# A change to a kernel

A Trainium2 kernel in raw Bass. Each change is traced through the code before it is run; then its result is given, and at the end why.

## The inputs

From the reference program:

~~~python
kernel_name = 'mk_seq_postln_d1_jaxref_r4_cc93b3'
_drawn_inputs = setup_inputs
def setup_inputs(seed: int=0):
    np.random.seed(seed)
    _w = jnp.asarray
    def _L0_attn_setup():
        import jax, jax.numpy as jnp
        import numpy as np
        FILTER_ORDER = 64
        def _pos_embedding(seq_len, dim):
            position = jnp.arange(seq_len, dtype=jnp.float32)[:, None]
            div_term = jnp.exp(jnp.arange(0, dim, 2, dtype=jnp.float32) * (-jnp.log(10000.0) / dim))
            ang = position * div_term
            pe = jnp.zeros((seq_len, dim), dtype=jnp.float32)
            pe = pe.at[:, 0::2].set(jnp.sin(ang))
            pe = pe.at[:, 1::2].set(jnp.cos(ang))
            return pe
        key = jax.random.key(seed)
        k1, k2, k3 = jax.random.split(key, 3)
        B, L, D = (4, 1024, 256)
        x = jax.random.normal(k1, (B, L, D), dtype=jnp.float32)
        W1 = jax.random.normal(k2, (FILTER_ORDER, D), dtype=jnp.float32) * (1.0 / np.sqrt(FILTER_ORDER))
        b1 = jnp.zeros((D,), dtype=jnp.float32)
        W2 = jax.random.normal(k3, (D, D), dtype=jnp.float32) * (1.0 / np.sqrt(D))
        b2 = jnp.zeros((D,), dtype=jnp.float32)
        return {'x': x, 'W1': W1, 'b1': b1, 'W2': W2, 'b2': b2}
    _L0_attn_in = _L0_attn_setup()
    def _L0_ffn_setup():
        import jax, jax.numpy as jnp
        import numpy as np
        NUM_EXPERTS = 8
        TOP_K = 2
        CAPACITY_FACTOR = 1.25
        key = jax.random.key(seed)
        ks = jax.random.split(key, 5)
        B, S, D, H, E = (4, 512, 256, 512, NUM_EXPERTS)
        scale = 0.02
        return {'x': jax.random.normal(ks[0], (B, S, D), dtype=jnp.float32), 'gate_w': jax.random.normal(ks[1], (E, D), dtype=jnp.float32) * scale, 'gate_proj_w': jax.random.normal(ks[2], (E, H, D), dtype=jnp.float32) * scale, 'up_proj_w': jax.random.normal(ks[3], (E, H, D), dtype=jnp.float32) * scale, 'down_proj_w': jax.random.normal(ks[4], (E, D, H), dtype=jnp.float32) * scale}
    _L0_ffn_in = _L0_ffn_setup()
    _d = {'L0_attn_x': _L0_attn_in['x'], 'L0_attn_W1': _L0_attn_in['W1'], 'L0_attn_b1': _L0_attn_in['b1'], 'L0_attn_W2': _L0_attn_in['W2'], 'L0_attn_b2': _L0_attn_in['b2'], 'L0_ffn_gate_w': _L0_ffn_in['gate_w'], 'L0_ffn_gate_proj_w': _L0_ffn_in['gate_proj_w'], 'L0_ffn_up_proj_w': _L0_ffn_in['up_proj_w'], 'L0_ffn_down_proj_w': _L0_ffn_in['down_proj_w']}
    _x0 = _d['L0_attn_x']
    _d['L0_attn_x'] = jax.random.normal(jax.random.fold_in(jax.random.key(seed), 1), (2, 2048, 256), dtype=_x0.dtype)
    del _x0
    return _d
def setup_inputs(seed=0):
    import zlib
    import numpy as np
    out = dict(_drawn_inputs(seed))
    spreads = {'L0_attn_b1': (0.0, 0.1), 'L0_attn_b2': (0.0, 0.1)}
    factors = {'L0_ffn_gate_w': 4.017,
     'L0_ffn_gate_proj_w': 3.601,
     'L0_ffn_up_proj_w': 3.581,
     'L0_ffn_down_proj_w': 3.575}
    for name, (base, spread) in spreads.items():
        noise = np.random.default_rng([zlib.crc32(name.encode()), seed]).standard_normal(out[name].shape)
        drawn = base * np.exp(spread * noise) if base else spread * noise
        out[name] = jnp.asarray(drawn.astype(out[name].dtype))
    for name, factor in factors.items():
        out[name] = (out[name] * factor).astype(out[name].dtype)
    return out
~~~

## The kernel

This version passes the check below. Parts that the changes do not touch are left out, as marked.

~~~python
from contextlib import ExitStack
import numpy as np
import concourse.bass as bass
from concourse import mybir
P = 128
B, L, D = 2, 2048, 256
T = B * L
NI = T // P
NB = NI // B
FO = 64
N1, N2 = L // P, P
GD = P // N1
LG = 8
LOADS = D // GD // LG
FILLS = D // GD // 2
CH = 32
NCH = D // CH
E, H, K = 8, 512, 2
CAP = int(1.25 * T / E)
RT = CAP // P
HALF = CAP // 2
ROWS = E * CAP
YS = 8
ZR = 4
DC, HC = D // P, H // P
WPART = DC * H
WSCALE = 16.0
EPS = 1e-5
OUT_OF_RANGE = 32768.0
F32 = mybir.dt.float32
F16 = mybir.dt.float16
U32 = mybir.dt.uint32
ALU = mybir.AluOpType
ACT = mybir.ActivationFunctionType
X = mybir.AxisListType.X
def constants():
# ... lines 37 to 48 left out
    across = np.zeros((GD, N1, N1, 2, GD))
# ... lines 50 to 54 left out
    forward, inverse = np.zeros((N1, P, 3, P)), np.zeros((N1, P, 3, P))
# ... lines 56 to 67 left out
    back = np.zeros((4, N1, 2, 2, N1, 4, 2))
# ... lines 69 to 71 left out
            back[q, :, 1, h, :, q, h] = -np.sin(th).T
    c["back"] = back.reshape(P, 2 * P).astype(f)
    c["ident"] = np.eye(P, dtype=f)
    c["below"] = np.triu(np.ones((P, P)), 1).astype(f)
    rows = np.zeros((P, K * E * NB + E + E))
    mask = np.ones((K * E, NB))
    mask[:, 0] = 0
    rows[:, 0:K * E * NB] = mask.reshape(-1)
    rows[:, K * E * NB:K * E * NB + E] = np.arange(E) * CAP - 1
    rows[:, K * E * NB + E:] = E - np.arange(E)
    c["rows"] = rows.astype(f)
    return c
def build(nc, xT, W1, b1, W2, b2, gateT, experts, posT, across, forward, inverse, back, ident, below, rows, out):
    fil_dram = nc.dram_tensor("fil_dram", (D, L), F32, kind="Internal").ap()
    xg_dram = [nc.dram_tensor(f"xg{k}_dram", (ROWS, D), F32, kind="Internal").ap() for k in range(K)]
    y_dram = [nc.dram_tensor(f"y{k}_dram", (ROWS, D), F32, kind="Internal").ap() for k in range(K)]
    ctx = ExitStack()
    with ctx:
        def sem(name):
            return ctx.enter_context(nc.semaphore(name))
        def sb(stack, name, shape, dt=F32):
            return stack.enter_context(nc.sbuf_tensor(name, shape, dt))
        xn = sb(ctx, "xn", [P, NI, D])
        c_ident = sb(ctx, "c_ident", [P, P])
        c_below = sb(ctx, "c_below", [P, P])
        c_rows = sb(ctx, "c_rows", [P, K * E * NB + 2 * E])
        c_ones = sb(ctx, "c_ones", [P, P])
        c_gate = sb(ctx, "c_gate", [P, DC, E])
# ... lines 100 to 141 left out
        yg = [sb(moe, f"yg{s}", [P, D]) for s in range(YS)]
        run = ExitStack()
        wst = [sb(run, f"wst{s}", [P, WPART]) for s in range(2)]
        xg = [sb(run, f"xg{s}", [P, RT, D]) for s in range(2)]
        xth = [sb(run, f"xth{s}", [P, DC, CAP], F16) for s in range(2)]
        xtl = [sb(run, f"xtl{s}", [P, DC, CAP], F16) for s in range(2)]
        ah = [sb(run, f"ah{s}", [P, HC, CAP], F16) for s in range(2)]
        al = [sb(run, f"al{s}", [P, HC, CAP], F16) for s in range(2)]
        s32 = [sb(run, f"s32_{s}", [P, HALF]) for s in range(2)]
        a32 = [sb(run, f"a32_{s}", [P, HALF]) for s in range(2)]
        ysb = [sb(run, f"ysb{s}", [P, RT, D]) for s in range(2)]
        run.close()
        fin = [sb(moe, f"fin{u}", [P, YS, D]) for u in range(2)]
        moe.close()
        ps = ctx.enter_context(nc.psum_tensor("ps", [P, 8, 512], F32))
        in_filter, in_across, in_back, in_const = (sem(n) for n in ("in_filter", "in_across", "in_back", "in_const"))
        in_ring = [sem(f"in_ring{s}") for s in range(2)]
        in_mats = [sem(f"in_mats{s}") for s in range(4)]
        fil_stored = [sem(f"fil_stored{c}") for c in range(DC)]
        zero_stored = sem("zero_stored")
        put_done = [sem(f"put_done{k}") for k in range(K)]
        in_xg = [sem(f"in_xg{s}") for s in range(2)]
        in_w = [sem(f"in_w{s}") for s in range(2)]
        y_stored = [sem(f"y_stored{s}") for s in range(2)]
        in_yg = [sem(f"in_yg{s}") for s in range(YS)]
# ... lines 167 to 174 left out
        cols_turned, xts_done, logits_full, normed, gsum_full = (sem(n) for n in ("cols_turned", "xts_done", "logits_full", "normed", "gsum_full"))
        r_step, e_ready, e_done, tot_ready, base_full, idx_ready, gate_done = (sem(n) for n in (
            "r_step", "e_ready", "e_done", "tot_ready", "base_full", "idx_ready", "gate_done"))
        xt_full, xth_done, xtl_done = sem("xt_full"), sem("xth_done"), sem("xtl_done")
        wh_done, wl_done = sem("wh_done"), sem("wl_done")
        gu_full, s_done, a_done, ah_done, al_done = (sem(n) for n in ("gu_full", "s_done", "a_done", "ah_done", "al_done"))
        y_full, y_done = sem("y_full"), sem("y_done")
        yg_used = sem("yg_used")
        fin_step, fin_sq, fin_scale, fin_done = (sem(n) for n in ("fin_step", "fin_sq", "fin_scale", "fin_done"))
        XT_PER = (RT + 1) // 2
        Q_PER = 2 * HC
        TURNED = (4, 5, 7)
        TURNS_AT = {1: (0, 1), 3: (2,)}
        src_x = xT.rearrange("b (s g p) (n m) -> b s (p n) g m", s=LOADS, g=LG, n=N1)
        src_f = fil_dram.rearrange("(s g p) (n m) -> s (p n) g m", s=LOADS, g=LG, n=N1)
        xg_v = [t.rearrange("(n j p) d -> n p j d", j=RT, p=P) for t in xg_dram]
# ... lines 191 to 193 left out
        def x1_columns(t, j4, s):
            return t[:, :, bass.ds(8 * GD * j4 + s * 2 * GD, 2 * GD)].rearrange("p k (g d) -> p k g d", g=2)
        block = ctx.enter_context(nc.Block())
        @block.sync
        def _(sp):
            for dst, src in ((w1[:, :], W1), (bias[:, 0, :], b1), (pos[:, :], posT), (w2[:, :, :], W2), (bias[:, 1, :], b2)):
                sp.dma_start(dst, src).then_inc(in_filter, 16)
            sp.dma_start(c_across[:, :], across).then_inc(in_across, 16)
            def load_ring(m, l2, s, src):
                sp.wait_ge(x1_full, 4 * (LOADS * m + 2 * l2 + s) + 4)
                sp.dma_start(ring[s][:, :, :], src[2 * l2 + s]).then_inc(in_ring[s], 16)
            def load_mats(s, k, both=True):
                sp.dma_start(matf[s].rearrange("p m h c -> p (m h c)"), forward[k]).then_inc(in_mats[s], 16)
                if both:
                    sp.dma_start(mati[s].rearrange("p m c -> p (m c)"), inverse[k]).then_inc(in_mats[s], 16)
# ... lines 209 to 217 left out
            with sp.Fori(1, N1 // 4) as k4:
                for s in range(4):
                    sp.wait_ge(fwd_full, 4 * k4 + s - 3)
                    load_mats(s, 4 * k4 + s, both=False)
            for s in range(4):
                sp.wait_ge(fwd_full, N1 + s - 3)
                load_mats(s, s)
            for s in range(2):
                load_ring(2, 0, s, src_x[1])
            with sp.Fori(1, N1 // 4) as k4:
                for s in range(4):
                    sp.wait_ge(z_full, 4 * k4 + s - 3)
                    load_mats(s, 4 * k4 + s)
            for s in range(2):
                load_ring(2, 1, s, src_x[1])
            with sp.Fori(0, N1 // 4) as k4:
                for s in range(4):
                    sp.wait_ge(z_full, N1 + 4 * k4 + s - 3)
                    load_mats(s, 4 * k4 + s)
            def load_rows(s, k, e):
                n = k * E + e
                sp.wait_ge(xt_full, XT_PER * (n + 1))
                sp.dma_start(xg[s][:, :, :], xg_v[k][e]).then_inc(in_xg[s], 16)
            def load_weights(e, parity):
                for j in range(3):
                    s = (3 * parity + j) % 2
                    sp.wait_ge(wl_done, 3 * e + j + 1)
                    sp.dma_start(wst[s][:, :], experts[e, :, j * WPART:(j + 1) * WPART]).then_inc(in_w[s], 16)
            def store_y(s, k, e):
                n = k * E + e
                sp.wait_ge(y_done, 2 + RT * (n + 1))
                sp.dma_start(y_v[k][e], ysb[s][:, :, :]).then_inc(y_stored[s], 16)
            sp.wait_ge(gate_done, 1)
            load_weights(0, 0)
            sp.wait_ge(put_done[0], 16 * NI)
            load_rows(0, 0, 0)
            load_rows(1, 0, 1)
            load_rows(0, 0, 2)
            load_weights(1, 1)
            with sp.Fori(0, (E - 4) // 2) as e2:
                e = 2 * e2 + 1
                for s in (1, 0):
                    load_rows(s, 0, e + (1 - s) + 2)
                    load_weights(e + (1 - s) + 1, 1 - s)
                    store_y(1 - s, 0, e + (1 - s) - 1)
            load_rows(1, 0, E - 1)
            load_weights(E - 2, 0)
            store_y(0, 0, E - 4)
            sp.wait_ge(put_done[1], 16 * NI)
            load_rows(0, 1, 0)
            load_weights(E - 1, 1)
            store_y(1, 0, E - 3)
            load_rows(1, 1, 1)
            store_y(0, 0, E - 2)
            load_rows(0, 1, 2)
            store_y(1, 0, E - 1)
            with sp.Fori(0, (E - 4) // 2) as e2:
                e = 2 * e2 + 1
                for s in (1, 0):
                    load_rows(s, 1, e + (1 - s) + 2)
                    store_y(1 - s, 1, e + (1 - s) - 1)
            load_rows(1, 1, E - 1)
            for e in range(E - 4, E):
                store_y(e % 2, 1, e)
            for b in range(B):
                with sp.Fori(0, NB // 4) as g:
                    sp.wait_ge(fin_done, 2 * YS + b * NB + 4 * (g + 1))
                    sp.dma_start(out_v[b, :, bass.ds(4 * g, 4), :], xn[:, bass.ds(b * NB + 4 * g, 4), :]).then_inc(out_stored, 16)
            sp.wait_ge(out_stored, 16 * (NI // 4))
        @block.gpsimd
        def _(pool):
            nc.gpsimd.memset(zeros[:, :], 0.0).then_inc(zeros_set, 1)
            nc.gpsimd.memset(c_ones[:, :], 1.0).then_inc(zeros_set, 1)
            pool.wait_ge(zeros_set, 2)
            for k in range(K):
                with pool.Fori(0, ROWS // P // ZR) as n:
                    pool.wait_ge(fwd_full, k * N1 + n + 4)
                    pool.dma_start(xg_zero[k][n], zeros[:, :]).then_inc(zero_stored, 16)
            pool.wait_ge(zero_stored, 16 * K * (ROWS // P // ZR))
            for b in range(B):
                pool.wait_ge(normed, NB * (b + 1))
                pool.wait_ge(idx_ready, b + 1)
                for k in range(K):
                    for i in range(b * NB, (b + 1) * NB):
                        nc.gpsimd.indirect_dma_start(
                            xg_dram[k][:, :], bass.IndirectOffsetOnAxis(ap=idx_put[:, k, i:i + 1], axis=0), xn[:, i, :], None,
                            bounds_check=ROWS - 1, oob_is_err=False).then_inc(put_done[k], 16)
            pool.sem_inc(yg_used, YS)
            for k in range(K):
                for s in range(2):
                    pool.wait_ge(y_stored[s], 16 * (E // 2) * (k + 1) + 16)
                for i in range(NI):
                    pool.wait_ge(yg_used, k * NI + i + 1)
                    nc.gpsimd.indirect_dma_start(
                        yg[i % YS][:, :], None, y_dram[k][:, :],
                        bass.IndirectOffsetOnAxis(ap=idx_get[:, k, i:i + 1], axis=0)).then_inc(in_yg[i % YS], 16)
        @block.scalar
        def _(act):
# ... lines 316 to 327 left out
            for n in range(DC * 4):
# ... lines 329 to 331 left out
                if n % 4 == 3:
                    act.wait_ge(f_done, n + 1)
                    act.wait_ge(tap_done, n // 4 + 1)
                    act.dma_start(fil_dram[(n // 4) * P:(n // 4 + 1) * P, :], fT[:, n // 4, :]).then_inc(fil_stored[n // 4], 16)
            act.dma_start(c_back[:, :, :], back.rearrange("p (h m) -> p h m", h=2)).then_inc(in_back, 16)
            for dst, src in ((c_ident[:, :], ident), (c_below[:, :], below), (c_rows[:, :], rows), (c_gate[:, :, :], gateT)):
                act.dma_start(dst, src).then_inc(in_const, 16)
            def keep_x1(m, buf):
                with act.Fori(0, FILLS // 4) as j4:
                    for s in range(4):
                        act.wait_ge(x1_full, 8 + FILLS * m + 4 * j4 + s + 1)
                        nc.scalar.activation(x1_columns(buf[0], j4, s), ps[:, s, :].rearrange("p (g k d) -> p k g d", g=2, d=GD),
                                             ACT.Copy).then_inc(x1h_done, 1)
            zv = z.rearrange("p c k -> p k c")
            def keep_z(b, k, s):
                act.wait_ge(z_full, b * N1 + k + 1)
                nc.scalar.activation(zv[:, bass.ds(2 * k, 2), :], ps[:, 4 + s, :].rearrange("p (r c) -> p r c", r=2),
                                     ACT.Copy).then_inc(z_done, 1)
            def keep_back(b):
                with act.Fori(0, NCH // 2) as c2:
                    for s in range(2):
                        act.wait_ge(back_full, NCH * b + 2 * c2 + s + 1)
                        nc.scalar.activation(xn[:, b * NB:(b + 1) * NB, bass.ds((2 * c2 + s) * CH, CH)],
                                             ps[:, 6 + s, :].rearrange("p (d i) -> p i d", i=NB), ACT.Copy).then_inc(back_kept, 1)
            def keep_turned(b):
                for q in range(NB // 2):
                    n = b * (NB // 2) + q
                    act.wait_ge(cols_turned, n + 1)
                    if n >= 3:
                        act.wait_ge(logits_full, n - 2)
                    nc.scalar.activation(xts[q % 3][:, :, :, :].rearrange("p t c r -> p (t c r)"), ps[:, TURNED[q % 3], :], ACT.Copy).then_inc(xts_done, 1)
            def normalise(lo, hi):
                for i in range(lo, hi):
                    nc.scalar.activation(xn[:, i, :], xn[:, i, :], ACT.Identity, bias=lnt[:, 7, i:i + 1], scale=lnt[:, 6, i:i + 1]).then_inc(normed, 1)
            def deviation(b):
                act.wait_ge(ln_step, 9 * b + 6)
                nc.scalar.activation(lnt[:, 5, b * NB:(b + 1) * NB], lnt[:, 3, b * NB:(b + 1) * NB], ACT.Sqrt).then_inc(sq_done, 1)
            def exps(b):
                act.wait_ge(e_ready, b + 1)
                act.wait_ge(cols_turned, NB // 2 * (b + 1))
                nc.scalar.activation(rt[:, 2, :], rt[:, 1, :], ACT.Exp).then_inc(e_done, 1)
# ... lines 373 to 398 left out
            deviation(1)
            exps(1)
            normalise(NB, 2 * NB)
            def turn_hi(n, s, j):
                w = 2 if 2 * j + 1 < RT else 1
                act.wait_ge(xt_full, 2 * XT_PER + XT_PER * n + j + 1)
                nc.scalar.activation(
                    xth[s][:, :, 2 * j * P:(2 * j + w) * P].rearrange("p c (t r) -> p t c r", t=w),
                    ps[:, 4 + j % 2, 0:w * D].rearrange("p (t c r) -> p t c r", t=w, c=DC), ACT.Copy).then_inc(xth_done, 1)
            def weights_hi(e, parity, j):
                s = (3 * parity + j) % 2
                act.wait_ge(in_w[s], 24 * (e - parity) + 16 * ((3 * parity + j) // 2 + 1))
                nc.scalar.activation(wh[:, bass.ds(e, 1), j * WPART:(j + 1) * WPART],
                                     wst[s][:, :].unsqueeze(1), ACT.Copy, scale=WSCALE).then_inc(wh_done, 1)
            def a_hi(n, s, j):
                act.wait_ge(a_done, 2 + Q_PER * n + j + 1)
                nc.scalar.activation(ah[s][:, j // 2, (j % 2) * HALF:(j % 2 + 1) * HALF], a32[j % 2][:, :],
                                     ACT.Copy).then_inc(ah_done, 1)
            def keep_y(n, s, t):
                if t == 0:
                    act.wait_ge(y_stored[s], 8 * (n - s) + 16)
                act.wait_ge(y_full, RT * n + t + 1)
                nc.scalar.activation(ysb[s][:, t, :], ps[:, 6 + (RT * s + t) % 2, 0:D], ACT.Copy, scale=1.0 / WSCALE).then_inc(y_done, 1)
            def expert(n, s, split=False, turn=True, last_rows=True):
                for j in range(Q_PER):
                    act.wait_ge(gu_full, Q_PER * n + j + 1)
                    act.wait_ge(a_done, Q_PER * n + j + 1)
                    nc.scalar.activation(s32[j % 2][:, :], ps[:, 2 * (j % 2), 0:HALF], ACT.Silu, scale=1.0 / WSCALE).then_inc(s_done, 1)
                    if j:
                        a_hi(n, s, j - 1)
                    if turn and j in TURNS_AT:
                        for t in TURNS_AT[j]:
                            turn_hi(n + 1, 1 - s, t)
                    if last_rows and 2 <= j < 2 + RT:
                        keep_y(n - 1, 1 - s, j - 2)
                    if split and j in (2, 4, 6):
                        weights_hi(n + 1, 1 - s, j // 2 - 1)
                a_hi(n, s, Q_PER - 1)
            for j in range(3):
                weights_hi(0, 0, j)
            for j in range(XT_PER):
                turn_hi(0, 0, j)
            expert(0, 0, split=True, last_rows=False)
            with act.Fori(0, (E - 2) // 2) as n2:
# ... lines 443 to 465 left out
        @block.tensor
        def _(pe):
            pe.sem_inc(x1_full, 8)
            pe.sem_inc(xt_full, 2 * XT_PER)
            mm = nc.tensor.matmul
            pe.wait_ge(in_filter, 80)
            for n in range(DC * 4):
# ... lines 473 to 476 left out
            for n in range(DC * 4):
# ... lines 478 to 480 left out
                for c in range(DC):
                    last = mm(ps[:, 4 + n % 4, :], w2[:, c, (n // 4) * P:(n // 4 + 1) * P],
                              hT[:, c, (n % 4) * 512:(n % 4 + 1) * 512], start=(c == 0), stop=(c == DC - 1))
                last.then_inc(f_full, 1)
            def go_across(m):
                with pe.Fori(0, LOADS // 2) as l2:
                    for s in range(2):
                        pe.wait_ge(in_ring[s], 16 * (LOADS // 2 * m + l2 + 1))
                        for j in range(4):
                            pe.wait_ge(x1_done, FILLS * m + 8 * l2 + 4 * s + j + 1)
                            for g in range(2):
                                last = mm(ps[:, j, g * 256:(g + 1) * 256], ring[s][:, 2 * j + g, :], c_across[:, :],
                                          start=True, stop=True)
                            last.then_inc(x1_full, 1)
# ... lines 495 to 500 left out
                def product(o, terms):
                    for n, (j, xhi, xlo) in enumerate(terms):
                        whi, wlo = matf[ms][:, j, 0, :], matf[ms][:, j, 1, :]
                        mm(o, whi, xhi, start=(n == 0), stop=False)
                        mm(o, whi, xlo, start=False, stop=False)
                        last = mm(o, wlo, xhi, start=False, stop=(n == 1))
                    return last
                product(ps[:, s, 0:D], ((0, reh, rel), (2, imh, iml)))
                product(ps[:, s, D:2 * D], ((1, reh, rel), (0, imh, iml))).then_inc(fwd_full, 1)
            def forward_x(b, k, s, ms):
                pe.wait_ge(prod_done, 2 * (N1 * b + k) + 2)
                forward(1 + b, k, x1b, s, ms)
# ... lines 513 to 521 left out
            def go_back(b):
                with pe.Fori(0, NCH // 2) as c2:
                    for s in range(2):
                        pe.wait_ge(zt_done, NCH * b + 2 * c2 + s + 1)
                        pe.wait_ge(back_kept, NCH * b + 2 * c2 + s + 1)
                        zs = zt[s].rearrange("p (d h i) -> p h d i", h=2, i=NB)
                        for h in range(2):
                            last = mm(ps[:, 6 + s, :], c_back[:, h, :], zs[:, h], start=(h == 0), stop=(h == 1))
                        last.then_inc(back_full, 1)
            def logits(b):
                pe.wait_ge(back_kept, 2 + NCH * (b + 1))
                for q in range(NB // 2 + 2):
                    n = b * (NB // 2) + q
                    if q < NB // 2:
                        if n >= 3:
                            pe.wait_ge(xts_done, n - 2)
                        for s in range(2):
                            for c in range(DC):
                                o = s * D + c * P
                                last = nc.tensor.transpose(ps[:, TURNED[q % 3], o:o + P], xn[:, b * NB + 2 * q + s, c * P:(c + 1) * P], c_ident[:, :])
                        last.then_inc(cols_turned, 1)
                    if q >= 2:
                        pe.wait_ge(xts_done, n - 1)
                        for s in range(2):
                            i = 2 * (q - 2) + s
                            for c in range(DC):
                                last = mm(ps[:, 6, i * E:(i + 1) * E], xts[(q - 2) % 3][:, s, c, :], c_gate[:, c, :],
                                          start=(c == 0), stop=(c == DC - 1), skip_group_check=True)
                        last.then_inc(logits_full, 1)
            def ranks_base(b):
                pe.wait_ge(tot_ready, b + 1)
                last = mm(ps[:, 6, 2 * P:2 * P + K * E], c_below[:, :], tot[:, b, :], start=True, stop=(b == 0), skip_group_check=True)
                if b:
                    last = mm(ps[:, 6, 2 * P:2 * P + K * E], c_ones[:, :], tot[:, 0, :], start=False, stop=True, skip_group_check=True)
                last.then_inc(base_full, 1)
# ... lines 557 to 566 left out
            for b in range(B):
# ... lines 568 to 580 left out
                go_back(b)
                if b == 0:
                    go_across(2)
                    pe.wait_ge(in_const, 64)
                    pe.wait_ge(zeros_set, 2)
                    logits(0)
                    for c in range(DC):
                        last = mm(ps[:, 6, 3 * P:3 * P + E], c_ones[:, :], c_gate[:, c, :], start=(c == 0), stop=(c == DC - 1), skip_group_check=True)
                    last.then_inc(gsum_full, 1)
                else:
                    logits(1)
                    ranks_base(1)
            def turn(n, s, j):
                if j == 0:
                    pe.wait_ge(in_xg[s], 8 * (n - s) + 16)
                if j == 2:
                    pe.wait_ge(xtl_done, XT_PER * n + 1)
                for t in range(2 * j, min(2 * j + 2, RT)):
                    for c in range(DC):
                        o = (t % 2) * D + c * P
                        last = nc.tensor.transpose(ps[:, 4 + j % 2, o:o + P], xg[s][:, t, c * P:(c + 1) * P], c_ident[:, :])
                last.then_inc(xt_full, 1)
            def split_mm(o, whi, wlo, xhi, xlo, start, stop):
                mm(o, whi, xhi, start=start, stop=False)
                mm(o, whi, xlo, start=False, stop=False)
                return mm(o, wlo, xhi, start=False, stop=stop)
            def wslice(w, e, off, width):
                return w[:, bass.ds(e, 1), off:off + width].rearrange("p a c -> p (a c)")
            def down(n, e, s, t):
                pe.wait_ge(y_done, RT * n + t + 1)
                if t == 0:
                    pe.wait_ge(al_done, 2 + Q_PER * (n + 1))
                    pe.wait_ge(wl_done, 2 + 3 * (e + 1))
                for c in range(HC):
                    off = 2 * WPART + c * D
                    last = split_mm(ps[:, 6 + (RT * s + t) % 2, 0:D], ah[s][:, c, t * P:(t + 1) * P], al[s][:, c, t * P:(t + 1) * P],
                                    wslice(wh, e, off, D), wslice(wl, e, off, D), c == 0, c == HC - 1)
                last.then_inc(y_full, 1)
            def expert(n, e, s, turn_next=True, last_rows=True, last_e=None):
                pe.wait_ge(xtl_done, XT_PER * (n + 1))
                pe.wait_ge(wl_done, 2 + 3 * e + 2)
                for j in range(Q_PER):
                    pe.wait_ge(a_done, Q_PER * n + j + 1)
                    r = slice((j % 2) * HALF, (j % 2 + 1) * HALF)
                    for part in range(2):
                        for c in range(DC):
                            off = part * WPART + c * H + (j // 2) * P
                            last = split_mm(ps[:, 2 * (j % 2) + part, 0:HALF], wslice(wh, e, off, P), wslice(wl, e, off, P),
                                            xth[s][:, c, r], xtl[s][:, c, r], c == 0, c == DC - 1)
                    last.then_inc(gu_full, 1)
                    if turn_next:
                        for t in TURNS_AT.get(j + 1, ()):
                            turn(n + 1, 1 - s, t)
                    if last_rows and 1 <= j < 1 + RT:
                        down(n - 1, e - 1 if last_e is None else last_e, 1 - s, j - 1)
            for j in range(XT_PER):
                turn(0, 0, j)
            expert(0, 0, 0, last_rows=False)
            with pe.Fori(0, (E - 2) // 2) as e2:
                e = 2 * e2 + 1
# ... lines 641 to 652 left out
        def _(dve):
# ... lines 654 to 660 left out
            def keep_x1(m, buf):
                with dve.Fori(0, FILLS // 4) as j4:
                    for s in range(4):
                        dve.wait_ge(x1h_done, FILLS * m + 4 * j4 + s + 1)
                        v.tensor_tensor(x1_columns(buf[1], j4, s), ps[:, s, :].rearrange("p (g k d) -> p k g d", g=2, d=GD),
                                        x1_columns(buf[0], j4, s), ALU.subtract).then_inc(x1_done, 1)
            def multiply(b, k, s):
                n = N1 * b + k
                dve.wait_ge(fwd_full, N1 + n + 1)
                dve.wait_ge(y_ready, 2 * n + 2)
                xs = ps[:, s, :].rearrange("p (r d) -> p r d", r=2)
                fs = fhat[:, bass.ds(k, 1), :, :].rearrange("p a r d -> p (a r) d")
                v.tensor_tensor(prod[s][:, 0], xs, fs, ALU.mult).then_inc(prod_done, 1)
                v.tensor_tensor(prod[s][:, 1], xs[:, ::-1, :], fs, ALU.mult).then_inc(prod_done, 1)
                dve.wait_ge(prod_done, 2 * n + 6)
                dve.wait_ge(z_done, n + 3)
                for w, op in ((0, ALU.subtract), (1, ALU.add)):
                    v.tensor_tensor(yhat[s][:, w, :], prod[s][:, w, 0], prod[s][:, w, 1], op).then_inc(y_ready, 1)
            def turn_back(b):
                dve.wait_ge(z_done, 4 + N1 * (b + 1))
                for c in range(NCH):
                    n = NCH * b + c
                    if n >= 2:
                        dve.wait_ge(back_full, n - 1)
                    v.transpose(zt[c % 2][:, :], z[:, c * CH:(c + 1) * CH, :].rearrange("p c k -> p (c k)")).then_inc(zt_done, 1)
# ... lines 686 to 696 left out
            def moments(b):
                lo, hi = b * NB, (b + 1) * NB
                dve.wait_ge(back_kept, 2 + NCH * (b + 1))
                with dve.Fori(lo, hi) as i:
                    v.bn_stats(stats[:, bass.ds(i, 1), :].rearrange("p a c -> p (a c)"),
                               xn[:, bass.ds(i, 1), :].rearrange("p a c -> p (a c)")).then_inc(st_done, 1)
                dve.wait_ge(st_done, hi)
                for n, step in enumerate(norm_steps(stats[:, lo:hi], lo, hi)):
                    if n:
                        dve.wait_ge(ln_step, 9 * b + n)
                    step().then_inc(ln_step, 1)
                dve.wait_ge(sq_done, b + 1)
                v.reciprocal(lnt[:, 6, lo:hi], lnt[:, 5, lo:hi]).then_inc(ln_step, 1)
                dve.wait_ge(ln_step, 9 * b + 8)
                v.scalar_tensor_tensor(lnt[:, 7, lo:hi], lnt[:, 4, lo:hi], -1.0, lnt[:, 6, lo:hi], ALU.mult, ALU.mult).then_inc(ln_step, 1)
            count = [0]
            def step(ins):
                ins.then_inc(r_step, 1)
                count[0] += 1
                dve.wait_ge(r_step, count[0])
            def ie(k):
                return rt[:, k, :].rearrange("p (i e) -> p i e", e=E)
            def over_e(ap):
                return ap.unsqueeze(2).to_broadcast([P, NB, E])
            def flat(t):
                return t.rearrange("p k e i -> p (k e i)")
            KEI = K * E * NB
# ... lines 724 to 746 left out
            def count_up(b):
                step(v.tensor_tensor_scan(flat(scan), c_rows[:, 0:KEI], flat(oh), 0.0, ALU.mult, ALU.add))
                v.tensor_copy(tot[:, b, :], scan[:, :, :, NB - 1].rearrange("p k e -> p (k e)")).then_inc(tot_ready, 1)
                step(v.tensor_tensor(rk[:, :], region, oh[:, :], ALU.mult))
                step(v.tensor_reduce(red[:, 1], rk[:, :].rearrange("p k e i -> p k i e"), X, ALU.add))
            def place(b):
                dve.wait_ge(base_full, b + 1)
                step(v.tensor_tensor(rk[:, :], scan[:, :], ps[:, 6, 2 * P:2 * P + K * E].rearrange("p (k e) -> p k e", k=K).unsqueeze(3).to_broadcast([P, K, E, NB]), ALU.add))
                step(v.tensor_tensor(rk[:, :], rk[:, :], oh[:, :], ALU.mult))
                step(v.tensor_reduce(red[:, 0], rk[:, :].rearrange("p k e i -> p k i e"), X, ALU.add))
                step(v.tensor_scalar(red[:, 2], red[:, 0], float(CAP), OUT_OF_RANGE, ALU.is_gt, ALU.mult))
                step(v.tensor_tensor(red[:, 3], red[:, 0], red[:, 1], ALU.add))
                v.tensor_tensor(idx_put[:, :, b * NB:(b + 1) * NB], red[:, 3], red[:, 2], ALU.add).then_inc(idx_ready, 1)
            def weigh(b):
                mine = slice(b * NB, (b + 1) * NB)
                step(v.tensor_scalar(red[:, 5], red[:, 0], float(CAP), None, ALU.is_le))
                step(v.tensor_tensor(idx_get[:, :, mine], red[:, 3], red[:, 5], ALU.mult))
                step(v.tensor_reduce(small[:, 1, :], ie(2), X, ALU.add))
                step(v.reciprocal(small[:, 2, :], small[:, 1, :]))
                step(v.tensor_tensor(red[:, 4], small[:, 3:5, :], small[:, 2, :].unsqueeze(1).to_broadcast([P, K, NB]), ALU.mult))
                step(v.tensor_tensor(small[:, 6, :], red[:, 4, 0], red[:, 4, 1], ALU.add))
                step(v.tensor_scalar(small[:, 6, :], small[:, 6, :], 1e-9, None, ALU.add))
                step(v.reciprocal(small[:, 7, :], small[:, 6, :]))
                step(v.tensor_tensor(w_top[:, :, mine], red[:, 4], small[:, 7, :].unsqueeze(1).to_broadcast([P, K, NB]), ALU.mult))
                step(v.tensor_tensor(w_top[:, :, mine], w_top[:, :, mine], red[:, 5], ALU.mult))
# ... lines 772 to 780 left out
            turn_back(0)
            keep_x1(2, x1b)
            moments(0)
            dve.wait_ge(in_const, 64)
            for k in range(12):
                multiply(1, k, k % 2)
                if k == 0:
# ... lines 788 to 806 left out
            weigh(1)
            dve.wait_ge(zero_stored, 16 * K * (ROWS // P // ZR))
            dve.sem_inc(gate_done, 1)
            def turn_lo(n, s, j):
                w = 2 if 2 * j + 1 < RT else 1
                dve.wait_ge(xth_done, XT_PER * n + j + 1)
                cols = lambda t: t[:, :, 2 * j * P:(2 * j + w) * P].rearrange("p c (t r) -> p t c r", t=w)
                v.tensor_tensor(cols(xtl[s]), ps[:, 4 + j % 2, 0:w * D].rearrange("p (t c r) -> p t c r", t=w, c=DC),
                                cols(xth[s]), ALU.subtract).then_inc(xtl_done, 1)
            def weights_lo(e, parity, j):
                s = (3 * parity + j) % 2
                dve.wait_ge(wh_done, 3 * e + j + 1)
                part = lambda t: t[:, bass.ds(e, 1), j * WPART:(j + 1) * WPART].rearrange("p a c -> p (a c)")
                v.scalar_tensor_tensor(part(wl), wst[s][:, :], WSCALE, part(wh), ALU.mult, ALU.subtract).then_inc(wl_done, 1)
            def a_lo(n, s, j):
                dve.wait_ge(ah_done, Q_PER * n + j + 1)
                r = slice((j % 2) * HALF, (j % 2 + 1) * HALF)
                v.tensor_tensor(al[s][:, j // 2, r], a32[j % 2][:, :], ah[s][:, j // 2, r], ALU.subtract).then_inc(al_done, 1)
            def expert(n, s, split=False, turn=True):
                for j in range(Q_PER):
                    dve.wait_ge(s_done, Q_PER * n + j + 1)
                    dve.wait_ge(al_done, Q_PER * n + j + 1)
                    v.scalar_tensor_tensor(a32[j % 2][:, :], ps[:, 2 * (j % 2) + 1, 0:HALF], 1.0 / WSCALE, s32[j % 2][:, :],
                                           ALU.mult, ALU.mult).then_inc(a_done, 1)
                    if j:
                        a_lo(n, s, j - 1)
                    if turn and j in TURNS_AT:
                        for t in TURNS_AT[j]:
                            turn_lo(n + 1, 1 - s, t)
                    if split and j in (3, 5, 7):
                        weights_lo(n + 1, 1 - s, (j - 3) // 2)
                a_lo(n, s, Q_PER - 1)
            def add_choice(k, i, round8, j, to=None):
                dve.wait_ge(in_yg[j], 16 * (k * (NI // YS) + round8 + 1))
                col = xn[:, bass.ds(i, 1), :].rearrange("p a c -> p (a c)")
                v.scalar_tensor_tensor(col if to is None else to, yg[j][:, :], w_top[:, k, bass.ds(i, 1)], col, ALU.mult, ALU.add).then_inc(yg_used, 1)
            def add_four(g, parity):
                for j in range(4):
                    add_choice(0, 8 * g + 4 * parity + j, g, 4 * parity + j)
            for j in range(3):
                weights_lo(0, 0, j)
            for j in range(XT_PER):
                turn_lo(0, 0, j)
            expert(0, 0, split=True)
            with dve.Fori(0, (E - 2) // 2) as e2:
# ... lines 852 to 886 left out
def kernel(L0_attn_x, L0_attn_W1, L0_attn_b1, L0_attn_W2, L0_attn_b2, L0_ffn_gate_w, L0_ffn_gate_proj_w,
# ... lines 888 to 906 left out
    aps = {k: nc.dram_tensor(f"in_{k}", v.shape, mybir.dt.from_np(v.dtype), kind="ExternalInput").ap() for k, v in arrays.items()}
    out = nc.dram_tensor("out_y", (T, D), F32, kind="ExternalOutput").ap()
    build(nc, out=out, **aps)
# ... lines 910 to 912 left out
~~~

## The check

Each version is built for the chip and then run in the instruction-level simulator with its race detector on. The run must end, and the outputs must be finite and agree with the reference within bounds. A version can fail by a data race, a semaphore race, a deadlock, NaN or inf, wrong values, a read of memory that it has not written, or a refusal by the build. The simulator fills memory that was never written with NaN and refuses most reads of bytes that still belong to an earlier tile. The race detector takes semaphore waits and drains, with what follows from them, as order. Queue order serves between TensorE's matmuls and transposes, except in the row-tile case below; on another engine it does not order a compute instruction's write after an earlier compute instruction's read, whatever the distance. It also counts as data races, when nothing orders them, two engines on one PSUM bank and 32-partition quadrant, reads included; two matmuls from different row tiles of one tiling mode into one bank and quadrant; and two Pool instructions in which different Q7 cores both read or both write the same 16 partitions, the cores being counted from each operand's start partition. A wait on an engine's compute instruction covers its earlier compute instructions. Most reads of SBUF or PSUM bytes last written under another tensor's name are refused, padding included.

## Change 1, to the kernel above

~~~diff
--- before.py
+++ after.py
@@ -72,6 +72,7 @@
             back[q, :, 1, h, :, q, h] = -np.sin(th).T
     c["back"] = back.reshape(P, 2 * P).astype(f)
     c["ident"] = np.eye(P, dtype=f)
+    c["ident16"] = np.eye(P, dtype=np.float16)
     c["below"] = np.triu(np.ones((P, P)), 1).astype(f)
     rows = np.zeros((P, K * E * NB + E + E))
     mask = np.ones((K * E, NB))
@@ -81,7 +82,7 @@
     rows[:, K * E * NB + E:] = E - np.arange(E)
     c["rows"] = rows.astype(f)
     return c
-def build(nc, xT, W1, b1, W2, b2, gateT, experts, posT, across, forward, inverse, back, ident, below, rows, out):
+def build(nc, xT, W1, b1, W2, b2, gateT, experts, posT, across, forward, inverse, back, ident, ident16, below, rows, out):
     fil_dram = nc.dram_tensor("fil_dram", (D, L), F32, kind="Internal").ap()
     xg_dram = [nc.dram_tensor(f"xg{k}_dram", (ROWS, D), F32, kind="Internal").ap() for k in range(K)]
     y_dram = [nc.dram_tensor(f"y{k}_dram", (ROWS, D), F32, kind="Internal").ap() for k in range(K)]
@@ -93,6 +94,7 @@
             return stack.enter_context(nc.sbuf_tensor(name, shape, dt))
         xn = sb(ctx, "xn", [P, NI, D])
         c_ident = sb(ctx, "c_ident", [P, P])
+        c_ident16 = sb(ctx, "c_ident16", [P, P], F16)
         c_below = sb(ctx, "c_below", [P, P])
         c_rows = sb(ctx, "c_rows", [P, K * E * NB + 2 * E])
         c_ones = sb(ctx, "c_ones", [P, P])
@@ -142,9 +144,9 @@
         yg = [sb(moe, f"yg{s}", [P, D]) for s in range(YS)]
         run = ExitStack()
         wst = [sb(run, f"wst{s}", [P, WPART]) for s in range(2)]
-        xg = [sb(run, f"xg{s}", [P, RT, D]) for s in range(2)]
-        xth = [sb(run, f"xth{s}", [P, DC, CAP], F16) for s in range(2)]
-        xtl = [sb(run, f"xtl{s}", [P, DC, CAP], F16) for s in range(2)]
+        xg = sb(run, "xg", [P, RT, D])
+        xgh, xgl = sb(run, "xgh", [P, RT, D], F16), sb(run, "xgl", [P, RT, D], F16)
+        xt = [sb(run, f"xt{s}", [P, 2, DC, CAP], F16) for s in range(2)]
         ah = [sb(run, f"ah{s}", [P, HC, CAP], F16) for s in range(2)]
         al = [sb(run, f"al{s}", [P, HC, CAP], F16) for s in range(2)]
         s32 = [sb(run, f"s32_{s}", [P, HALF]) for s in range(2)]
@@ -153,6 +155,9 @@
         run.close()
         fin = [sb(moe, f"fin{u}", [P, YS, D]) for u in range(2)]
         moe.close()
+        halves = ExitStack()
+        ps16 = halves.enter_context(nc.psum_tensor("ps16", [P, 8, 1024], F16))
+        halves.close()
         ps = ctx.enter_context(nc.psum_tensor("ps", [P, 8, 512], F32))
         in_filter, in_across, in_back, in_const = (sem(n) for n in ("in_filter", "in_across", "in_back", "in_const"))
         in_ring = [sem(f"in_ring{s}") for s in range(2)]
@@ -160,7 +165,7 @@
         fil_stored = [sem(f"fil_stored{c}") for c in range(DC)]
         zero_stored = sem("zero_stored")
         put_done = [sem(f"put_done{k}") for k in range(K)]
-        in_xg = [sem(f"in_xg{s}") for s in range(2)]
+        in_xg = sem("in_xg")
         in_w = [sem(f"in_w{s}") for s in range(2)]
         y_stored = [sem(f"y_stored{s}") for s in range(2)]
         in_yg = [sem(f"in_yg{s}") for s in range(YS)]
@@ -175,16 +180,18 @@
         cols_turned, xts_done, logits_full, normed, gsum_full = (sem(n) for n in ("cols_turned", "xts_done", "logits_full", "normed", "gsum_full"))
         r_step, e_ready, e_done, tot_ready, base_full, idx_ready, gate_done = (sem(n) for n in (
             "r_step", "e_ready", "e_done", "tot_ready", "base_full", "idx_ready", "gate_done"))
+        rows_hi, rows_lo = sem("rows_hi"), sem("rows_lo")
         xt_full, xth_done, xtl_done = sem("xt_full"), sem("xth_done"), sem("xtl_done")
         wh_done, wl_done = sem("wh_done"), sem("wl_done")
         gu_full, s_done, a_done, ah_done, al_done = (sem(n) for n in ("gu_full", "s_done", "a_done", "ah_done", "al_done"))
         y_full, y_done = sem("y_full"), sem("y_done")
         yg_used = sem("yg_used")
         fin_step, fin_sq, fin_scale, fin_done = (sem(n) for n in ("fin_step", "fin_sq", "fin_scale", "fin_done"))
-        XT_PER = (RT + 1) // 2
+        XT_PER = 3
+        RW = RT - 1
         Q_PER = 2 * HC
         TURNED = (4, 5, 7)
-        TURNS_AT = {1: (0, 1), 3: (2,)}
+        TURNS_AT = {3: (0, 1), 5: (2,)}
         src_x = xT.rearrange("b (s g p) (n m) -> b s (p n) g m", s=LOADS, g=LG, n=N1)
         src_f = fil_dram.rearrange("(s g p) (n m) -> s (p n) g m", s=LOADS, g=LG, n=N1)
         xg_v = [t.rearrange("(n j p) d -> n p j d", j=RT, p=P) for t in xg_dram]
@@ -234,10 +241,11 @@
                 for s in range(4):
                     sp.wait_ge(z_full, N1 + 4 * k4 + s - 3)
                     load_mats(s, 4 * k4 + s)
-            def load_rows(s, k, e):
+            def load_rows(k, e):
                 n = k * E + e
-                sp.wait_ge(xt_full, XT_PER * (n + 1))
-                sp.dma_start(xg[s][:, :, :], xg_v[k][e]).then_inc(in_xg[s], 16)
+                if not (isinstance(n, int) and n == 0):
+                    sp.wait_ge(rows_lo, n)
+                sp.dma_start(xg[:, :, :], xg_v[k][e]).then_inc(in_xg, 16)
             def load_weights(e, parity):
                 for j in range(3):
                     s = (3 * parity + j) % 2
@@ -250,33 +258,33 @@
             sp.wait_ge(gate_done, 1)
             load_weights(0, 0)
             sp.wait_ge(put_done[0], 16 * NI)
-            load_rows(0, 0, 0)
-            load_rows(1, 0, 1)
-            load_rows(0, 0, 2)
+            load_rows(0, 0)
+            load_rows(0, 1)
+            load_rows(0, 2)
             load_weights(1, 1)
             with sp.Fori(0, (E - 4) // 2) as e2:
                 e = 2 * e2 + 1
                 for s in (1, 0):
-                    load_rows(s, 0, e + (1 - s) + 2)
+                    load_rows(0, e + (1 - s) + 2)
                     load_weights(e + (1 - s) + 1, 1 - s)
                     store_y(1 - s, 0, e + (1 - s) - 1)
-            load_rows(1, 0, E - 1)
+            load_rows(0, E - 1)
             load_weights(E - 2, 0)
             store_y(0, 0, E - 4)
             sp.wait_ge(put_done[1], 16 * NI)
-            load_rows(0, 1, 0)
+            load_rows(1, 0)
             load_weights(E - 1, 1)
             store_y(1, 0, E - 3)
-            load_rows(1, 1, 1)
+            load_rows(1, 1)
             store_y(0, 0, E - 2)
-            load_rows(0, 1, 2)
+            load_rows(1, 2)
             store_y(1, 0, E - 1)
             with sp.Fori(0, (E - 4) // 2) as e2:
                 e = 2 * e2 + 1
                 for s in (1, 0):
-                    load_rows(s, 1, e + (1 - s) + 2)
+                    load_rows(1, e + (1 - s) + 2)
                     store_y(1 - s, 1, e + (1 - s) - 1)
-            load_rows(1, 1, E - 1)
+            load_rows(1, E - 1)
             for e in range(E - 4, E):
                 store_y(e % 2, 1, e)
             for b in range(B):
@@ -334,7 +342,7 @@
                     act.wait_ge(tap_done, n // 4 + 1)
                     act.dma_start(fil_dram[(n // 4) * P:(n // 4 + 1) * P, :], fT[:, n // 4, :]).then_inc(fil_stored[n // 4], 16)
             act.dma_start(c_back[:, :, :], back.rearrange("p (h m) -> p h m", h=2)).then_inc(in_back, 16)
-            for dst, src in ((c_ident[:, :], ident), (c_below[:, :], below), (c_rows[:, :], rows), (c_gate[:, :, :], gateT)):
+            for dst, src in ((c_ident[:, :], ident), (c_ident16[:, :], ident16), (c_below[:, :], below), (c_rows[:, :], rows), (c_gate[:, :, :], gateT)):
                 act.dma_start(dst, src).then_inc(in_const, 16)
             def keep_x1(m, buf):
                 with act.Fori(0, FILLS // 4) as j4:
@@ -399,12 +407,19 @@
             deviation(1)
             exps(1)
             normalise(NB, 2 * NB)
+            def split_hi(n):
+                act.wait_ge(in_xg, 16 * (n + 1))
+                act.wait_ge(xt_full, XT_PER * (n + 1))
+                nc.scalar.activation(xgh[:, :, :], xg[:, :, :], ACT.Copy).then_inc(rows_hi, 1)
             def turn_hi(n, s, j):
-                w = 2 if 2 * j + 1 < RT else 1
-                act.wait_ge(xt_full, 2 * XT_PER + XT_PER * n + j + 1)
-                nc.scalar.activation(
-                    xth[s][:, :, 2 * j * P:(2 * j + w) * P].rearrange("p c (t r) -> p t c r", t=w),
-                    ps[:, 4 + j % 2, 0:w * D].rearrange("p (t c r) -> p t c r", t=w, c=DC), ACT.Copy).then_inc(xth_done, 1)
+                if j == 1:
+                    return
+                act.wait_ge(xt_full, XT_PER * (n + 1) + j + 1)
+                if j == 0:
+                    nc.scalar.activation(xt[s][:, 0, :, 0:RW * P].rearrange("p c (t r) -> p t c r", t=RW),
+                                         ps16[:, 4, 0:RW * D].rearrange("p (t c r) -> p t c r", t=RW, c=DC), ACT.Copy).then_inc(xth_done, 1)
+                else:
+                    nc.scalar.activation(xt[s][:, :, :, RW * P:], ps16[:, 4, 0:2 * D].rearrange("p (h c r) -> p h c r", h=2, c=DC), ACT.Copy).then_inc(xth_done, 1)
             def weights_hi(e, parity, j):
                 s = (3 * parity + j) % 2
                 act.wait_ge(in_w[s], 24 * (e - parity) + 16 * ((3 * parity + j) // 2 + 1))
@@ -424,6 +439,8 @@
                     act.wait_ge(gu_full, Q_PER * n + j + 1)
                     act.wait_ge(a_done, Q_PER * n + j + 1)
                     nc.scalar.activation(s32[j % 2][:, :], ps[:, 2 * (j % 2), 0:HALF], ACT.Silu, scale=1.0 / WSCALE).then_inc(s_done, 1)
+                    if turn and j == 0:
+                        split_hi(n + 1)
                     if j:
                         a_hi(n, s, j - 1)
                     if turn and j in TURNS_AT:
@@ -436,6 +453,7 @@
                 a_hi(n, s, Q_PER - 1)
             for j in range(3):
                 weights_hi(0, 0, j)
+            split_hi(0)
             for j in range(XT_PER):
                 turn_hi(0, 0, j)
             expert(0, 0, split=True, last_rows=False)
@@ -466,7 +484,7 @@
         @block.tensor
         def _(pe):
             pe.sem_inc(x1_full, 8)
-            pe.sem_inc(xt_full, 2 * XT_PER)
+            pe.sem_inc(xt_full, XT_PER)
             mm = nc.tensor.matmul
             pe.wait_ge(in_filter, 80)
             for n in range(DC * 4):
@@ -581,7 +599,7 @@
                 go_back(b)
                 if b == 0:
                     go_across(2)
-                    pe.wait_ge(in_const, 64)
+                    pe.wait_ge(in_const, 80)
                     pe.wait_ge(zeros_set, 2)
                     logits(0)
                     for c in range(DC):
@@ -590,15 +608,17 @@
                 else:
                     logits(1)
                     ranks_base(1)
-            def turn(n, s, j):
+            def turn(n, j):
                 if j == 0:
-                    pe.wait_ge(in_xg[s], 8 * (n - s) + 16)
-                if j == 2:
-                    pe.wait_ge(xtl_done, XT_PER * n + 1)
-                for t in range(2 * j, min(2 * j + 2, RT)):
+                    pe.wait_ge(rows_hi, n + 1)
+                elif j == 1:
+                    pe.wait_ge(rows_lo, n + 1)
+                else:
+                    pe.wait_ge(xth_done, 2 * n + 1)
+                for m, (x, t) in enumerate([((xgh, xgl)[j], t) for t in range(RW)] if j < 2 else [(xgh, RW), (xgl, RW)]):
                     for c in range(DC):
-                        o = (t % 2) * D + c * P
-                        last = nc.tensor.transpose(ps[:, 4 + j % 2, o:o + P], xg[s][:, t, c * P:(c + 1) * P], c_ident[:, :])
+                        o = m * D + c * P
+                        last = nc.tensor.transpose(ps16[:, 4 + j % 2, o:o + P], x[:, t, c * P:(c + 1) * P], c_ident16[:, :])
                 last.then_inc(xt_full, 1)
             def split_mm(o, whi, wlo, xhi, xlo, start, stop):
                 mm(o, whi, xhi, start=start, stop=False)
@@ -617,7 +637,8 @@
                                     wslice(wh, e, off, D), wslice(wl, e, off, D), c == 0, c == HC - 1)
                 last.then_inc(y_full, 1)
             def expert(n, e, s, turn_next=True, last_rows=True, last_e=None):
-                pe.wait_ge(xtl_done, XT_PER * (n + 1))
+                pe.wait_ge(xth_done, 2 * (n + 1))
+                pe.wait_ge(xtl_done, n + 1)
                 pe.wait_ge(wl_done, 2 + 3 * e + 2)
                 for j in range(Q_PER):
                     pe.wait_ge(a_done, Q_PER * n + j + 1)
@@ -626,15 +647,15 @@
                         for c in range(DC):
                             off = part * WPART + c * H + (j // 2) * P
                             last = split_mm(ps[:, 2 * (j % 2) + part, 0:HALF], wslice(wh, e, off, P), wslice(wl, e, off, P),
-                                            xth[s][:, c, r], xtl[s][:, c, r], c == 0, c == DC - 1)
+                                            xt[s][:, 0, c, r], xt[s][:, 1, c, r], c == 0, c == DC - 1)
                     last.then_inc(gu_full, 1)
                     if turn_next:
                         for t in TURNS_AT.get(j + 1, ()):
-                            turn(n + 1, 1 - s, t)
+                            turn(n + 1, t)
                     if last_rows and 1 <= j < 1 + RT:
                         down(n - 1, e - 1 if last_e is None else last_e, 1 - s, j - 1)
             for j in range(XT_PER):
-                turn(0, 0, j)
+                turn(0, j)
             expert(0, 0, 0, last_rows=False)
             with pe.Fori(0, (E - 2) // 2) as e2:
                 e = 2 * e2 + 1
@@ -781,7 +802,7 @@
             turn_back(0)
             keep_x1(2, x1b)
             moments(0)
-            dve.wait_ge(in_const, 64)
+            dve.wait_ge(in_const, 80)
             for k in range(12):
                 multiply(1, k, k % 2)
                 if k == 0:
@@ -807,12 +828,14 @@
             weigh(1)
             dve.wait_ge(zero_stored, 16 * K * (ROWS // P // ZR))
             dve.sem_inc(gate_done, 1)
+            def split_lo(n):
+                dve.wait_ge(rows_hi, n + 1)
+                v.tensor_tensor(xgl[:, :, :], xg[:, :, :], xgh[:, :, :], ALU.subtract).then_inc(rows_lo, 1)
             def turn_lo(n, s, j):
-                w = 2 if 2 * j + 1 < RT else 1
-                dve.wait_ge(xth_done, XT_PER * n + j + 1)
-                cols = lambda t: t[:, :, 2 * j * P:(2 * j + w) * P].rearrange("p c (t r) -> p t c r", t=w)
-                v.tensor_tensor(cols(xtl[s]), ps[:, 4 + j % 2, 0:w * D].rearrange("p (t c r) -> p t c r", t=w, c=DC),
-                                cols(xth[s]), ALU.subtract).then_inc(xtl_done, 1)
+                if j == 1:
+                    dve.wait_ge(xt_full, XT_PER * (n + 1) + 2)
+                    v.tensor_copy(xt[s][:, 1, :, 0:RW * P].rearrange("p c (t r) -> p t c r", t=RW),
+                                  ps16[:, 5, 0:RW * D].rearrange("p (t c r) -> p t c r", t=RW, c=DC)).then_inc(xtl_done, 1)
             def weights_lo(e, parity, j):
                 s = (3 * parity + j) % 2
                 dve.wait_ge(wh_done, 3 * e + j + 1)
@@ -828,6 +851,8 @@
                     dve.wait_ge(al_done, Q_PER * n + j + 1)
                     v.scalar_tensor_tensor(a32[j % 2][:, :], ps[:, 2 * (j % 2) + 1, 0:HALF], 1.0 / WSCALE, s32[j % 2][:, :],
                                            ALU.mult, ALU.mult).then_inc(a_done, 1)
+                    if turn and j == 0:
+                        split_lo(n + 1)
                     if j:
                         a_lo(n, s, j - 1)
                     if turn and j in TURNS_AT:
@@ -845,6 +870,7 @@
                     add_choice(0, 8 * g + 4 * parity + j, g, 4 * parity + j)
             for j in range(3):
                 weights_lo(0, 0, j)
+            split_lo(0)
             for j in range(XT_PER):
                 turn_lo(0, 0, j)
             expert(0, 0, split=True)
~~~

### Trace

1. The hunks, in order.
- `constants`, `build` signature: new fp16 identity `ident16`.
- `c_ident16` [P,128] F16 in `ctx`, 256 bytes per partition.
- `xg` goes from two slots to one; `xgh`, `xgl` (F16) are new; `xth`/`xtl` become `xt[s]` [P,2,DC,CAP].
- `ps16` [P,8,1024] F16 is opened and closed before `ps`.
- `in_xg` becomes one semaphore; `rows_hi`, `rows_lo` are new; `XT_PER = 3`, `RW = 4`, `TURNS_AT = {3:(0,1), 5:(2,)}`.
- SP: `load_rows(k, e)` waits `rows_lo`.
- ACT: a fifth constant load, `split_hi`, a new `turn_hi`.
- PE: `xt_full` seed 3 instead of 6, `in_const` 80, new `turn`, new waits in `expert`.
- DVE: `in_const` 80, `split_lo`, new `turn_lo`.

2. Numbers. CAP = 640, RT = 5, Q_PER = 8, DC = 2, D = 256. The old XT_PER was (5+1)//2 = 3, so unseen uses of that name keep their value. Space in `run`: two xg (10240) plus four of 2560 (10240) come out; 5120 + 2560 + 2560 + 2·5120 = 20480 go in. The sums are equal, so only the 256 bytes in `ctx` are added. The total cannot be formed from the printed lines.

3. Constants. The ACT loop now issues five DMAs on `in_const`, 5·16 = 80, and both printed waits are 80. PE waits for 80 before `logits(0)`, well ahead of its first `c_ident16` read. `ident16` is float16 and its destination is F16. `kernel` and the end of the array list are partly left out; `mybir.dt.from_np(v.dtype)` carries the dtype.

4. Is an fp16 transpose into `ps16` legal and correctly placed? Input, identity and output are all F16. The PSUM page of the Trainium skill lets a transpose write its input dtype uncast, and states that 2-byte outputs land properly at unit step, in even runs starting on 4-byte boundaries. Here each run is 128 elements at `o = m*D + c*P`, at most 896, ending at 1024 elements = 2048 bytes. That is exactly one bank. The same page says such a transpose clears its bank's bits. Gate/up uses banks 0-3, down uses 6 and 7, and turns use 4 and 5, so no open accumulation is hit.

5. Names in PSUM. `ps16` covers the same bytes as `ps`. `turn_hi` j=0 reads `ps16[:, 4, 0:1024]`, which 4·2 transposes wrote under `ps16`. j=2 reads 0:512, written by the four transposes of (xgh, 4) and (xgl, 4). `turn_lo` reads bank 5, 0:1024, from `turn(n,1)`. No printed expert line reads banks 4 or 5 through `ps` any more. The names match.

6. Layout. For j=0 the element order is t, c, r on both sides, into columns 0:512 of half 0. For j=1 the same goes into half 1. For j=2 the source is h, c, r with hi at offset 0 and lo at 256, into `xt[s][:, :, :, 512:640]`. Together these fill 2·2·640 elements. The matmuls read `xt[s][:, 0, c, r]` as hi and `[:, 1, c, r]` as lo, with the former roles. The split is done before the transpose rather than after it; it is elementwise, so the values are the same.

7. `xt_full` counts, seed 3. `split_hi(0)` waits 3, met by the seed. `turn_hi(0,0,0)` waits 4, which is `turn(0,0)`; `turn_lo` waits 5, `turn(0,1)`; `turn_hi(0,0,2)` waits 6. For n=7: 25, 26, 27, where the seed plus 7·3 earlier turns gives 24. Right. `xth_done` rises by two per n: `turn(n,2)` waits 2n+1, the copy out of j=0; `expert` waits 2(n+1). `xtl_done` rises by one, and `expert` waits n+1.

8. Can PE overwrite bank 4 or 5 while it is read?
- `turn(n,0)` writes bank 4 after `rows_hi >= n+1`. `split_hi(n)` stands on ACT after `turn_hi(n-1,·,2)`, and a wait on an engine's compute instruction covers its earlier compute instructions.
- `turn(n,1)` writes bank 5 after `rows_lo >= n+1`, covering `turn_lo(n-1)`.
- `turn(n,2)` rewrites bank 4 after `xth_done >= 2n+1`.
Bank collisions: ACT reads only bank 4, DVE only bank 5, and each PE write is behind the reader of its bank. For n=0, older users of banks 4 and 5 on ACT precede `split_hi(0)`.

9. Reuse of the single row buffer. Load n waits `rows_lo >= n`, so `split_lo(n-1)` has read `xg`; that one waited `rows_hi`, so ACT's read is covered as well. `xgh`: `split_hi(n+1)` waits `xt_full >= 3(n+2)`, all turns of n, and `turn(n,1)` itself waited `rows_lo >= n+1`, so DVE's read is included. `xgl`: `split_lo(n+1)` follows `rows_hi`, hence the same turns. The first load of all skips `rows_lo` but stands behind `gate_done` and `put_done[0]`.
Can two loads mix on `in_xg`? Load n+1 is issued only after `split_lo(n)`, which follows the wait for 16(n+1). Only one is in flight.

10. `xt[s]` reuse. ACT writes `xt[1-s]` at j=3 of expert n after `gu_full >= 8n+4`, past every gate/up matmul of expert n-1. DVE's write waits for `turn(n+1,1)`, issued by PE later still. `turn_hi` j=2 and `turn_lo` may overlap in time in one tensor: ACT writes columns 512:640 of both halves, DVE 0:512 of half 1. The bytes are disjoint. Strided interleaving between ACT and DVE already occurs in `x1_columns`, where ACT writes one column group while DVE reads another.

11. Does the queue order deadlock? Expert n: ACT at j=0 issues Silu, then `split_hi(n+1)`, needing load n+1 and the turns of n. DVE at j=0 finishes `a32`, which needs only `s_done`, then waits `rows_hi`. PE after j=2 does turns 0 and 1; ACT/DVE take them at j=3; PE after j=4 does turn 2 on `xth_done` from ACT j=3; ACT takes it at j=5. Silu j=3 needs `gu_full` of PE j=3, which comes before turn 2. PE's down at j=4 needs `keep_y` t=1, also at ACT j=3. No circle.

12. SP. Load 1 waits `rows_lo` 1 from the prologue. Load 2 waits 2, produced in expert 0 at j=0, before `weights_hi(1,·)` at j=2 needs `load_weights(1,1)`. In the loop, e=1: load 3 waits 3 (expert 1, j=0), then weights 2, then store 0. Middle: load 8 waits 8 (expert 6, j=0), then weights 7, used from j=2 of expert 6. Load 9 follows store 5, finished in expert 6, and is needed in expert 8. Load 12 follows store 8, finished in expert 9, needed in expert 11. Load 15 waits 15, `split_lo(14)` in expert 13. Each load arrives before its `split_hi`. The calls with `turn=False` lie in left-out lines.

13. `fin` covers 2·8192 bytes from `wst`: `fin[1]` lies over `xg`, `xgh` and 512 bytes of `xgl`. Its values come after `in_yg` for k=1, hence after the last `y_stored`, hence after every turn and split. Closed.

14. Operand legality: `xgh`, `xgl` and `xt` are SBUF writes in fp16; DVE's copy has one PSUM input. Legal.

15. Forecast. No fault follows from the printed lines. The riskiest new access is PE's rewrite of bank 4 for `turn(n,2)`, closed by `pe.wait_ge(xth_done, 2 * n + 1)`; next is the single `xg`, closed by `sp.wait_ge(rows_lo, n)`. Residual doubt: the space total and unseen calls. The version should pass.

Verdict before the run: it passes the check (chance of passing: 87 in 100).

### Result

The version passed the check.

## Why change 1 passed

A near version failed with a data race:

~~~text
PsumBankConflict: PSUM bank conflict (core 0): Activation READ(ps16) and the earlier DVE READ(ps16) both use PSUM bank 4, partitions 0-31, and nothing orders them: the earlier instruction is DVE instruction #323 and engine Activation is only synchronized with DVE instructions through #321.
Prior Instruction I-6847 : DVE TensorCopy wait:S[xt_full]>=6 out=[dt.float16@xtl0_set+512:[[1280, 128], [640, 2], [1, 128]]] in=[dt.float16@ps16_set+4352:[[8192, 128], [1, 256]]]  update:S[xtl_done]++1
[cut]
~~~

From that version to this one (the hunks that bear on the fault; one other is left out):

~~~diff
--- before.py
+++ after.py
@@ -147,6 +147,5 @@
         xg = sb(run, "xg", [P, RT, D])
         xgh, xgl = sb(run, "xgh", [P, RT, D], F16), sb(run, "xgl", [P, RT, D], F16)
-        xth = [sb(run, f"xth{s}", [P, DC, CAP], F16) for s in range(2)]
-        xtl = [sb(run, f"xtl{s}", [P, DC, CAP], F16) for s in range(2)]
+        xt = [sb(run, f"xt{s}", [P, 2, DC, CAP], F16) for s in range(2)]
         ah = [sb(run, f"ah{s}", [P, HC, CAP], F16) for s in range(2)]
         al = [sb(run, f"al{s}", [P, HC, CAP], F16) for s in range(2)]
@@ -418,8 +417,8 @@
                 act.wait_ge(xt_full, XT_PER * (n + 1) + j + 1)
                 if j == 0:
-                    nc.scalar.activation(xth[s][:, :, 0:RW * P].rearrange("p c (t r) -> p t c r", t=RW),
+                    nc.scalar.activation(xt[s][:, 0, :, 0:RW * P].rearrange("p c (t r) -> p t c r", t=RW),
                                          ps16[:, 4, 0:RW * D].rearrange("p (t c r) -> p t c r", t=RW, c=DC), ACT.Copy).then_inc(xth_done, 1)
                 else:
-                    nc.scalar.activation(xth[s][:, :, RW * P:], ps16[:, 4, 0:D].rearrange("p (c r) -> p c r", c=DC), ACT.Copy).then_inc(xth_done, 1)
+                    nc.scalar.activation(xt[s][:, :, :, RW * P:], ps16[:, 4, 0:2 * D].rearrange("p (h c r) -> p h c r", h=2, c=DC), ACT.Copy).then_inc(xth_done, 1)
             def weights_hi(e, parity, j):
                 s = (3 * parity + j) % 2
@@ -640,5 +639,5 @@
             def expert(n, e, s, turn_next=True, last_rows=True, last_e=None):
                 pe.wait_ge(xth_done, 2 * (n + 1))
-                pe.wait_ge(xtl_done, 2 * (n + 1))
+                pe.wait_ge(xtl_done, n + 1)
                 pe.wait_ge(wl_done, 2 + 3 * e + 2)
                 for j in range(Q_PER):
@@ -834,12 +833,8 @@
                 v.tensor_tensor(xgl[:, :, :], xg[:, :, :], xgh[:, :, :], ALU.subtract).then_inc(rows_lo, 1)
             def turn_lo(n, s, j):
-                if j == 0:
-                    return
-                dve.wait_ge(xt_full, XT_PER * (n + 1) + j + 1)
                 if j == 1:
-                    v.tensor_copy(xtl[s][:, :, 0:RW * P].rearrange("p c (t r) -> p t c r", t=RW),
+                    dve.wait_ge(xt_full, XT_PER * (n + 1) + 2)
+                    v.tensor_copy(xt[s][:, 1, :, 0:RW * P].rearrange("p c (t r) -> p t c r", t=RW),
                                   ps16[:, 5, 0:RW * D].rearrange("p (t c r) -> p t c r", t=RW, c=DC)).then_inc(xtl_done, 1)
-                else:
-                    v.tensor_copy(xtl[s][:, :, RW * P:], ps16[:, 4, D:2 * D].rearrange("p (c r) -> p c r", c=DC)).then_inc(xtl_done, 1)
             def weights_lo(e, parity, j):
                 s = (3 * parity + j) % 2
~~~

The place most easily broken is bank 4 after `turn(n,2)`, which puts the last row block of both `xgh` and `xgl` there, high half in elements 0:256 and low half in 256:512. In this version one ACT instruction drains both, reading `ps16[:, 4, 0:2 * D]` into `xt[s][:, :, :, RW * P:]`. The joint `xt` tensor makes that a single write, and DVE reads only bank 5.

In the near version `turn_hi` read `ps16[:, 4, 0:D]` on ACT while `turn_lo` read `ps16[:, 4, D:2 * D]` on DVE, both after the same `xt_full` count. I-6847 is that DVE copy: `xt_full` 3 + 2 + 1 = 6, offset 4·1024 + 256 = 4352. The ACT side is cut from the message; likely it is `turn_hi(0, 0, 2)`.

The rule comes from the message and the check: two engines on one bank and 32-partition quadrant conflict when nothing orders them, reads and disjoint columns included. The PSUM page of the Trainium skill agrees, having measured ScalarE reads against VectorE reads raising the error on trn2. This kernel on a chip: not run.

PE's rewrites of bank 4 stay behind `pe.wait_ge(xth_done, 2 * n + 1)` and the next `rows_hi`, which follows ACT's last copy in ACT's queue.

The trace in hindsight. The forecast was right. Step 8 decided it: "ACT reads only bank 4, DVE only bank 5", exactly what the near version lacked. Step 10 has false words: the DVE write waits for `turn(n+1,1)`, "issued by PE later still". PE issues that turn after its j=2 matmuls (`gu_full` 8n+3), before the j=3 ones that give the 8n+4 just named; it still follows every gate/up matmul of expert n-1, so the reuse holds. Step 11 says that `a32` "needs only `s_done`"; the code also has `dve.wait_ge(al_done, Q_PER * n + j + 1)`, a count that DVE's own earlier `a_lo` raises, so there is still no circle. The run settles for the simulator the space doubt of step 2, and the left-out array list of step 3 and `turn=False` calls of step 12. Step 15 ranked the rewrite of bank 4 as riskiest; the near failure was the shared read of that bank.

To carry over. When a transpose packs two halves into one PSUM bank, check which engine drains each half: two engines reading disjoint columns of one bank and quadrant need an order between them, or one engine must read both.
